# A change to a kernel

A Trainium2 kernel in raw Bass. Each change is traced through the code before it is run; then its result is given, and at the end why.

## The inputs

The reference program's inputs, by name, type and shape:

~~~text
x: float32 [128, 64, 1024]
itok_B_8_3872: int32 [128]
L0_cond_log_dt: float32 [64]
L0_cond_C: float32 [64, 64, 2]
L0_cond_log_A_real: float32 [64, 64]
L0_cond_A_imag: float32 [64, 64]
L0_cond_D: float32 [64]
L0_ffn_route_w: float32 [8, 1024]
L0_ffn_A: float32 [8, 16, 1024]
L0_ffn_Bw: float32 [8, 1024, 16]
~~~

## The kernel

This version passes the check below. Parts that the changes do not touch are left out, as marked.

~~~python
import concourse.bass as bass
import numpy as np
from concourse import mybir
from contextlib import ExitStack
F32 = mybir.dt.float32
F32R = mybir.dt.float32r
I32 = mybir.dt.int32
ALU = mybir.AluOpType
ACT = mybir.ActivationFunctionType
AX = mybir.AxisListType
P = 128
ROUND = 12582912.0
TURN = 6.283185
def conv_ffn_kernel(nc, x, lens, log_dt, Cw, log_A_real, A_imag, D, route_w, Aw, Bw, out):
    B, H, L = x.shape
    N = A_imag.shape[1]
    E, R, _ = Aw.shape
    ER = E * R
    NB = L // P
    NE = NB // 2
    Q = 2 * P
    NS = NE - 1
    NW = ER + E
    HALF = L // 2
# ... lines 25 to 27 left out
    with ctx:
        def sb(name, shape, dt=F32):
            return ctx.enter_context(nc.sbuf_tensor(name, shape, dt))
        def bank(name):
            return ctx.enter_context(nc.psum_tensor(name, [P, 512], F32))
        def sem(name):
            return ctx.enter_context(nc.semaphore(name))
        ident = sb("ident", [P, P])
        twin = sb("twin", [P, P])
        egrid = sb("egrid", [P, Q])
# ... lines 38 to 55 left out
        V, VH, VL, RHO = range(4)
# ... lines 57 to 61 left out
        RHO_PARTS = [(0, H // 8), (H // 8, 3 * H // 8), (H // 2, H // 2)]
# ... lines 63 to 80 left out
        cprod = sb("cprod", [H, 2, 2, N])
        Craw = sb("Craw", [H, 2, N])
        CA = sb("CA", [H, 2, N])
        warm = sb("warm", [P, 1])
        phase = sb("phase", [H, 2, N])
        rr = sb("rr", [H, 2 * N])
        er = sb("er", [H, 2 * N])
        sine = sb("sine", [H, 2, N])
        sine_half = sb("sine_half", [H, 2, N])
        cm1 = sb("cm1", [H, 2, N])
        xt = [sb(f"xt{s}", [P, L]) for s in range(4)]
        Xhi = [sb(f"Xhi{s}", [P, 2, HALF], F32R) for s in range(2)]
        Xlo = [sb(f"Xlo{s}", [P, 2, HALF], F32R) for s in range(2)]
        xeven = sb("xeven", [P, HALF])
        turns_h = [sb(f"turns_h{s}", [P, Q]) for s in range(2)]
        turns_t = [sb(f"turns_t{s}", [P, Q]) for s in range(2)]
        whole = [sb(f"whole{s}", [P, Q]) for s in range(2)]
        frac1 = [sb(f"frac1_{s}", [P, Q]) for s in range(2)]
        frac2 = sb("frac2", [P, Q])
        fraction = [sb(f"fraction{s}", [P, Q]) for s in range(2)]
        wave = [sb(f"wave_{s}", [P, Q]) for s in range(2)]
        wave1 = sb("wave1", [P, Q])
        Grev = [sb(f"Grev{s}", [P, Q]) for s in range(2)]
        Ghi = [sb(f"Ghi{s}", [P, Q], F32R) for s in range(4)]
        Glo = [sb(f"Glo{s}", [P, Q], F32R) for s in range(4)]
        Mx = [sb(f"Mx{s}", [P, P + 1]) for s in range(2)]
        kcol = [sb(f"kcol{s}", [P, 2]) for s in range(2)]
        Bhi = [sb(f"Bhi{s}", [P, 2, P], F32R) for s in range(2)]
        Blo = [sb(f"Blo{s}", [P, 2, P], F32R) for s in range(2)]
        Traw = [sb(f"Traw{s}", [P, Q]) for s in range(2)]
        Thi = [sb(f"Thi{s}", [P, 2, P], F32R) for s in range(2)]
        Tlo = [sb(f"Tlo{s}", [P, 2, P], F32R) for s in range(2)]
        Sf = [sb(f"Sf{s}", [P, NS * P]) for s in range(2)]
        brought = sb("brought", [P, P])
        Shi = [sb(f"Shi{s}", [P, NS * P], F32R) for s in range(2)]
        Slo = [sb(f"Slo{s}", [P, NS * P], F32R) for s in range(2)]
        Y = sb("Y", [P, 2, NE, P])
        top = sb("top", [P, 1])
        rank = sb("rank", [P, E])
        best = sb("best", [P, 1])
        gate = sb("gate", [P, E])
        wh = sb("wh", [P, ER])
        whi = [sb(f"whi{s}", [P, P], F32R) for s in range(2)]
        wlo = [sb(f"wlo{s}", [P, P], F32R) for s in range(2)]
        ost = [sb(f"ost{s}", [P, L]) for s in range(2)]
        kdram = nc.dram_tensor("kdram", [2, P + Q], F32, kind="Internal").ap()
        psX = [bank("psXe"), bank("psXo")]
        psY = [bank("psYe"), bank("psYo")]
        psS = bank("psS")
        psZ = bank("psZ")
        psO = [bank("psO0"), bank("psO1")]
        psB = psO[0][:, :].rearrange("p (j w) -> p j w", j=2)[:, :, 0:P + 1]
        psWh = psZ[:, 256:256 + P]
        in_logs = sem("in_logs")
        in_par = sem("in_par")
        in_len = sem("in_len")
        in_D = sem("in_D")
        in_rw = sem("in_rw")
        in_A = sem("in_A")
        in_B = sem("in_B")
        pad_done = sem("pad_done")
        consts = sem("consts")
        cols_set = sem("cols_set")
        zero_row = sem("zero_row")
        v_set = sem("v_set")
        phases_done = sem("phases_done")
        sines_done = sem("sines_done")
        pack1_done = sem("pack1_done")
        pack2_done = sem("pack2_done")
        exps_set = sem("exps_set")
        den_set = sem("den_set")
        rden_set = sem("rden_set")
        ca_set = sem("ca_set")
        g_set = sem("g_set")
        tabs_turned = sem("tabs_turned")
        tab_done = sem("tab_done")
        rho_done = sem("rho_done")
        mag_done = sem("mag_done")
        mask_done = sem("mask_done")
        w_turned = sem("w_turned")
        w_done = sem("w_done")
        b_turned = sem("b_turned")
        bhi_set = sem("bhi_set")
        blo_set = sem("blo_set")
        x_in = [sem(f"x_in{s}") for s in range(4)]
        k_out = [sem(f"k_out{s}") for s in range(2)]
        t_in = [sem(f"t_in{s}") for s in range(2)]
        o_out = [sem(f"o_out{s}") for s in range(2)]
        turns_done = sem("turns_done")
        whole_done = sem("whole_done")
        frac1_done = sem("frac1_done")
        frac2_done = sem("frac2_done")
        frac_done = sem("frac_done")
        wave_done = sem("wave_done")
        wave1_done = sem("wave1_done")
        grev_done = sem("grev_done")
        ghi_done = sem("ghi_done")
        glo_done = sem("glo_done")
        mx_done = sem("mx_done")
        b_mm = sem("b_mm")
        kcol_done = sem("kcol_done")
        bhi_done = sem("bhi_done")
        blo_done = sem("blo_done")
        thi_done = sem("thi_done")
        tlo_done = sem("tlo_done")
        xt_done = sem("xt_done")
        xhi_done = sem("xhi_done")
        xeven_done = sem("xeven_done")
        xlo_even = sem("xlo_even")
        xlo_odd = sem("xlo_odd")
        s_mm = sem("s_mm")
        s0_copied = sem("s0_copied")
        brought_done = sem("brought_done")
        s_carried = sem("s_carried")
        shi_done = sem("shi_done")
        slo_done = sem("slo_done")
        y_mm = sem("y_mm")
        y_masked = sem("y_masked")
        z_mm = sem("z_mm")
        top_done = sem("top_done")
        rank_done = sem("rank_done")
        best_done = sem("best_done")
        gate_done = sem("gate_done")
        wh_done = sem("wh_done")
        wh_turned = sem("wh_turned")
        whi_done = sem("whi_done")
        wlo_done = sem("wlo_done")
        up_mm = sem("up_mm")
        added = sem("added")
        block = ctx.enter_context(nc.Block())
        class Head:
            def __init__(self, n):
                self.n = n
                self.half = n // 2
                self.quarter = n // 4
                self.s2 = n % 2
                self.s4 = n % 4
                self.there = 0 <= n < H
        def is_head(h, *numbers):
            return h.n in numbers
        def exponents(eng, start, n):
            heads = slice(start, start + n)
            eng.tensor_tensor(rho16[:, heads, :],
                              tab1[:, RHO, heads].rearrange("p (h a) -> p h a", a=1).to_broadcast([P, n, G16]),
                              grid16[:, :].rearrange("p (a g) -> p a g", a=1).to_broadcast([P, n, G16]),
                              ALU.mult).then_inc(rho_done, 1)
        def need(eng, s, count):
            if count > 0:
                eng.wait_ge(s, count)
        def run_steps(step):
            for i in range(H + 1):
                step(lambda d, i=i: Head(i + d))
        def col(t, h):
            return t[:, h.n:h.n + 1]
        def eo(t, j):
            return t[:, j, :]
        @block.sync
        def _(sp):
            sp.dma_start(logs[:, 0:N], log_A_real).then_inc(in_logs, 16)
            sp.dma_start(A_im[:, :], A_imag).then_inc(in_par, 16)
            sp.dma_start(C_nat[:, :, :], Cw).then_inc(in_par, 16)
            def head_rows(t, h):
                return bass.AP(t.tensor, h.n * L, [[H * L, P], [1, L]])
            def load_x(h):
                need(sp, added, (h.n - 3) * 2)
                sp.dma_start(xt[h.s4][:, :], head_rows(x, h)).then_inc(x_in[h.s4], 16)
            def turn_kernel(h):
                need(sp, thi_done, h.n - 1)
                need(sp, tlo_done, h.n - 1)
                need(sp, kcol_done, h.n * 2 + 2)
                with nc.allow_non_contiguous_dma(reason="a column of numbers"):
                    sp.dma_start(bass.AP(kdram.tensor, h.s2 * (P + Q), [[1, P], [P, 2], [1, 1]]),
                                 kcol[h.s2][:, :].rearrange("p (j a) -> p j a", a=1)).then_inc(k_out[h.s2], 16)
                need(sp, k_out[h.s2], h.half * 16 + 16)
                sp.dma_start(Traw[h.s2][:, :],
                             bass.AP(kdram.tensor, h.s2 * (P + Q), [[1, P], [1, Q]])
                             ).then_inc(t_in[h.s2], 16)
            def store_half(h, j):
                need(sp, added, h.n * 2 + j + 1)
                half = slice(j * 512, (j + 1) * 512)
                sp.dma_start(bass.AP(out.tensor, h.n * L + j * 512, [[H * L, P], [1, 512]]),
                             ost[h.s2][:, half]).then_inc(o_out[h.s2], 16)
            def store(h):
                need(sp, added, h.n * 2 + 2)
                sp.dma_start(head_rows(out, h), ost[h.s2][:, :]).then_inc(o_out[h.s2], 16)
            def step(head):
                if head(2).there:
                    load_x(head(2))
                    turn_kernel(head(2))
                if head(-1).there and not is_head(head(-1), H - 1):
                    store(head(-1))
            load_x(Head(0))
            sp.dma_start(A_nat[:, :], Aw.rearrange("e r d -> (e r) d")).then_inc(in_A, 16)
            sp.dma_start(route_nat[:, :], route_w).then_inc(in_rw, 16)
            sp.wait_ge(zero_row, 2)
            sp.dma_start(Dcol[P - 1:P, :], D.rearrange("(a h) -> a h", a=1)).then_inc(in_D, 16)
            for s in range(2):
                sp.dma_start(kdram[s:s + 1, Q:Q + P], zeros[:, :]).then_inc(pad_done, 16)
            with nc.allow_non_contiguous_dma(reason="expert rows of 16"):
                for e in range(E):
                    sp.dma_start(B_nat[:, :, e * R:(e + 1) * R],
                                 Bw[e].rearrange("(j p) r -> p j r", p=P)).then_inc(in_B, 16)
            sp.dma_start(lens_i[:, :], lens.partition_broadcast(P)).then_inc(in_len, 16)
            load_x(Head(1))
            sp.wait_ge(pad_done, 32)
            for n in range(2):
                turn_kernel(Head(n))
            run_steps(step)
            for j in range(2):
                store_half(Head(H - 1), j)
            for s in range(2):
                sp.wait_ge(o_out[s], 16 * (H // 2 + s))
                sp.wait_ge(k_out[s], 16 * (H // 2))
                sp.wait_ge(t_in[s], 16 * (H // 2))
        @block.gpsimd
        def _(pool):
            pool.memset(zeros[:, :], 0.0).then_inc(zero_row, 1)
            pool.memset(Dcol[:, :], 0.0).then_inc(zero_row, 1)
            pool.memset(ident[:, :], 0.0).then_inc(consts, 1)
            pool.memset(twin[:, :], 0.0).then_inc(consts, 1)
            pool.iota(egrid[:, :], pattern=[[-1, Q]], base=Q - 1, channel_multiplier=0,
                      allow_small_or_imprecise_dtypes=True).then_inc(consts, 1)
            pool.iota(grid16[:, :], pattern=[[-1, G16]], base=G16 - 1, channel_multiplier=0,
                      allow_small_or_imprecise_dtypes=True).then_inc(consts, 1)
            pool.iota(desc[:, :], pattern=[[-1, E]], base=E, channel_multiplier=0,
                      allow_small_or_imprecise_dtypes=True).then_inc(consts, 1)
            pool.iota(posn[:, :], pattern=[[P, NB]], base=0, channel_multiplier=1,
                      allow_small_or_imprecise_dtypes=True).then_inc(consts, 1)
            pool.wait_ge(consts, 6)
            pool.affine_select(out=ident[:, :], in_=ident[:, :], compare_op=ALU.not_equal, fill=1.0,
                               base=0, pattern=[[-1, P]], channel_multiplier=1).then_inc(consts, 1)
            pool.affine_select(out=twin[:, :], in_=twin[:, :], compare_op=ALU.not_equal, fill=1.0,
                               base=N, pattern=[[-1, P]], channel_multiplier=1).then_inc(consts, 1)
            pool.wait_ge(consts, 8)
# ... lines 315 to 321 left out
            def over(t):
                return t.rearrange("h (a n) -> h a n", a=1).to_broadcast([H, 2, N])
            pool.wait_ge(in_par, 32)
            pool.tensor_tensor(sq[:, 1, :], Ai, Ai, ALU.mult).then_inc(g_set, 1)
# ... lines 326 to 340 left out
            def turn_parts(h):
                need(pool, whole_done, h.n + 1)
                need(pool, frac2_done, h.n - 1)
                pool.tensor_tensor(frac1[h.s2][:, :], whole[h.s2][:, :], turns_h[h.s2][:, :],
                                   ALU.subtract).then_inc(frac1_done, 1)
# ... lines 346 to 362 left out
            def g_lo(h):
                need(pool, ghi_done, h.n + 1)
                need(pool, y_mm, (h.n - 3) * 2)
                pool.tensor_tensor(Glo[h.s4][:, :], Grev[h.s2][:, ::-1], Ghi[h.s4][:, :].bitcast(F32),
                                   ALU.subtract).then_inc(glo_done, 1)
            def t_lo(h):
                need(pool, thi_done, h.n + 1)
                need(pool, y_mm, (h.n - 1) * 2)
                pool.tensor_tensor(Tlo[h.s2][:, :, :].rearrange("p a b -> p (a b)"), Traw[h.s2][:, ::-1],
                                   Thi[h.s2][:, :, :].rearrange("p a b -> p (a b)").bitcast(F32),
                                   ALU.subtract).then_inc(tlo_done, 1)
            def x_lo(h):
                need(pool, xeven_done, h.n + 1)
                need(pool, y_mm, (h.n - 1) * 2)
                pool.tensor_tensor(Xlo[h.s2][:, 0, :], xeven[:, :], Xhi[h.s2][:, 0, :].bitcast(F32),
                                   ALU.subtract).then_inc(xlo_even, 1)
            def s_lo(h):
                need(pool, shi_done, h.n + 1)
                need(pool, y_mm, (h.n - 1) * 2)
                pool.tensor_tensor(Slo[h.s2][:, :], Sf[h.s2][:, :], Shi[h.s2][:, :].bitcast(F32),
                                   ALU.subtract).then_inc(slo_done, 1)
            def step(head):
                if head(0).there and not is_head(head(0), 0):
                    s_lo(head(0))
                if head(1).there:
                    x_lo(head(1))
                if head(3).there:
                    g_table(head(3))
                if head(1).there:
                    t_lo(head(1))
                if head(3).there:
                    g_lo(head(3))
                if head(4).there:
                    turn_parts(head(4))
            first = [Head(n) for n in range(4)]
            turn_parts(first[0])
            x_lo(first[0])
# ... lines 400 to 413 left out
        def _(act):
            with nc.allow_non_contiguous_dma(reason="64 numbers"):
                act.dma_start(logs[:, N:N + 1], log_dt.rearrange("(h a) -> h a", a=1)).then_inc(in_logs, 16)
            act.wait_ge(cols_set, 2)
            act.activation(warm[:, :], quarter[:, :], ACT.Sin)
            def turns(h):
                need(act, frac1_done, h.n - 1)
                need(act, whole_done, h.n - 1)
                act.activation(turns_h[h.s2][:, :], egrid[:, :], ACT.Identity,
                               scale=col(tab1[:, VH, :], h), bias=quarter[:, :]).then_inc(turns_done, 1)
                act.activation(turns_t[h.s2][:, :], egrid[:, :], ACT.Identity,
                               scale=col(tab1[:, V, :], h), bias=quarter[:, :]).then_inc(turns_done, 1)
            def sines(h):
                need(act, frac_done, h.n + 1)
                need(act, wave1_done, h.n - 1)
                act.activation(wave[h.s2][:, :], fraction[h.s2][:, :], ACT.Sin, scale=TURN).then_inc(wave_done, 1)
            def g_hi(h):
                need(act, grev_done, h.n + 1)
                need(act, y_mm, (h.n - 3) * 2)
                act.activation(Ghi[h.s4][:, :], Grev[h.s2][:, ::-1], ACT.Copy).then_inc(ghi_done, 1)
            def m_matrix(h):
                need(act, b_mm, h.n - 1)
                for j, table in enumerate((M0, M1)):
                    act.activation(Mx[h.s2][:, j * N:(j + 1) * N], twin[:, j * N:(j + 1) * N], ACT.Copy,
                                   scale=col(tab2[:, table, :], h)).then_inc(mx_done, 1)
                act.activation(Mx[h.s2][:, P:P + 1], col(tab2[:, CK, :], h), ACT.Copy).then_inc(mx_done, 1)
            def b_hi(h):
                need(act, b_mm, h.n + 1)
                need(act, k_out[h.s2], h.half * 16)
                act.activation(kcol[h.s2][:, 0:1], psB[:, 0, P:P + 1], ACT.Copy).then_inc(kcol_done, 1)
                act.activation(kcol[h.s2][:, 1:2], psB[:, 1, P:P + 1], ACT.Identity,
                               bias=Dcol[:, h.n:h.n + 1]).then_inc(kcol_done, 1)
                need(act, s_mm, h.n - 1)
                act.activation(Bhi[h.s2][:, :, :], psB[:, :, 0:P], ACT.Copy).then_inc(bhi_done, 1)
            def t_hi(h):
                need(act, t_in[h.s2], h.half * 16 + 16)
                need(act, y_mm, (h.n - 1) * 2)
                act.activation(Thi[h.s2][:, :, :].rearrange("p a b -> p (a b)"), Traw[h.s2][:, ::-1],
                               ACT.Copy).then_inc(thi_done, 1)
            def x_hi(h, j):
                need(act, xt_done, h.n * 2 + j + 1)
                need(act, y_mm, (h.n - 1) * 2)
                act.activation(eo(Xhi[h.s2], j), psX[j][:, :], ACT.Copy).then_inc(xhi_done, 1)
            def x_even(h):
                need(act, xlo_even, h.n)
                act.activation(xeven[:, :], psX[0][:, :], ACT.Copy).then_inc(xeven_done, 1)
            def first_state(h):
                need(act, s_mm, h.n + 1)
                need(act, shi_done, h.n - 1)
                need(act, slo_done, h.n - 1)
                act.activation(Sf[h.s2][:, 0:P], psS[:, 0:P], ACT.Copy).then_inc(s0_copied, 1)
            def s_hi(h):
                need(act, s_carried, h.n * 2 + 2)
                need(act, y_mm, (h.n - 1) * 2)
                act.activation(Shi[h.s2][:, :], Sf[h.s2][:, :], ACT.Copy).then_inc(shi_done, 1)
            def w_hi(h):
                need(act, wh_turned, h.n + 1)
                need(act, up_mm, (h.n - 1) * 2)
                act.activation(whi[h.s2][:, :], psWh, ACT.Copy).then_inc(whi_done, 1)
            def step(head):
                if head(0).there and not is_head(head(0), 0):
                    first_state(head(0))
                if head(4).there:
                    turns(head(4))
                if head(3).there:
                    m_matrix(head(3))
                if head(1).there and not is_head(head(0), 0):
                    x_hi(head(1), 0)
                    x_hi(head(1), 1)
                if head(0).there and not is_head(head(0), 0):
                    s_hi(head(0))
                if head(1).there and not is_head(head(0), 0):
                    x_even(head(1))
                if head(2).there:
                    b_hi(head(2))
                if head(3).there:
                    sines(head(3))
                if head(1).there:
                    t_hi(head(1))
                if head(-1).there:
                    w_hi(head(-1))
                if head(3).there:
                    g_hi(head(3))
            first = [Head(n) for n in range(4)]
            x_hi(first[0], 0)
            x_hi(first[0], 1)
            x_even(first[0])
            act.wait_ge(tabs_turned, 1)
            act.activation(tab1[:, :, :], psY[0][:, 0:4 * H].rearrange("p (t h) -> p t h", h=H),
                           ACT.Copy).then_inc(tab_done, 1)
            act.wait_ge(phases_done, 1)
            act.activation(sine[:, :, :], phase[:, :, :], ACT.Sin, scale=TURN).then_inc(sines_done, 1)
            act.activation(sine_half[:, :, :], phase[:, :, :], ACT.Sin, scale=TURN / 2).then_inc(sines_done, 1)
            act.wait_ge(consts, 10)
            act.wait_ge(tab_done, 1)
            turns(first[0])
            act.wait_ge(rho_done, 3)
            act.activation(magP[:, :, :], rho16[:, :, :], ACT.Exp, scale=float(G16)).then_inc(mag_done, 1)
            act.activation(magQ[:, :, :], rho16[:, :, :], ACT.Exp).then_inc(mag_done, 1)
            sines(first[0])
            act.wait_ge(tabs_turned, 2)
            act.activation(tab2[:, :, :], psY[1][:, 0:5 * H].rearrange("p (t h) -> p t h", h=H),
                           ACT.Copy).then_inc(tab_done, 1)
            act.wait_ge(tab_done, 2)
            m_matrix(first[0])
            turns(first[1])
            m_matrix(first[1])
            act.wait_ge(in_D, 16)
            b_hi(first[0])
            sines(first[1])
            turns(first[2])
            g_hi(first[0])
            b_hi(first[1])
            g_hi(first[1])
            for j in range(2):
                act.wait_ge(b_turned, j + 1)
                act.activation(Bw_hi[:, j * 512:(j + 1) * 512], psY[j][:, :],
                               ACT.Copy).then_inc(bhi_set, 1)
            t_hi(first[0])
            first_state(first[0])
            sines(first[2])
            m_matrix(first[2])
            x_hi(first[1], 0)
            x_hi(first[1], 1)
            x_even(first[1])
            turns(first[3])
            s_hi(first[0])
            g_hi(first[2])
            run_steps(step)
        @block.vector
        def _(dve):
            count = [0]
            def link(ins, but=0):
                count[0] += 1
                ins.then_inc(v_set, 1)
                dve.wait_ge(v_set, count[0] - but)
            TS, TT, STT = dve.tensor_scalar, dve.tensor_tensor, dve.scalar_tensor_tensor
            LOG2E, LN2_HI, LN2_LO = 1.4426950408889634, 0.693359375, -2.12194440e-4
            TAYLOR = (1 / 720, 1 / 120, 1 / 24, 1 / 6, 0.5, 1.0)
            def horner(p, r, c):
                return STT(p, p, c, r, ALU.add, ALU.mult)
            v, k, r, p, t = (ex[:, j, 0:N + 1] for j in range(5))
            dve.memset(quarter[0:N, :], -0.25).then_inc(cols_set, 1)
            dve.memset(quarter[N:P, :], 0.0).then_inc(cols_set, 1)
            dve.wait_ge(in_logs, 32)
            link(TS(v, logs[:, :], 88.0, -87.0, ALU.min, ALU.max))
            link(TS(k, v, LOG2E, ROUND, ALU.mult, ALU.add))
            link(TS(k, k, ROUND, None, ALU.subtract))
# ... lines 562 to 586 left out
            link(TS(V0, w[:, :], inv, None, ALU.mult), 1)
            link(TS(v, rr[:, :], 88.0, -87.0, ALU.min, ALU.max), 1)
            link(dve.tensor_copy(w12[:, :], w[:, :]), 1)
            link(TS(k, v, LOG2E, ROUND, ALU.mult, ALU.add), 1)
# ... lines 591 to 619 left out
            link(TS(t.bitcast(I32), t.bitcast(I32), 23, None, ALU.logical_shift_left), 1)
            TS(phase[:, :, :], phase[:, :, :], 0.5, -0.5, ALU.min, ALU.max).then_inc(phases_done, 1)
            dve.wait_ge(v_set, count[0])
            link(STT(er[:, :], p, 1.0, t, ALU.add, ALU.mult), 1)
# ... lines 624 to 631 left out
            def over(t):
                return t.rearrange("h (a n) -> h a n", a=1).to_broadcast([H, 2, N])
            def whole_turns(h):
                need(dve, turns_done, h.n * 2 + 2)
                need(dve, frac1_done, h.n - 1)
                dve.tensor_scalar(whole[h.s2][:, :], turns_t[h.s2][:, :], ROUND, ROUND,
                                  ALU.add, ALU.subtract).then_inc(whole_done, 1)
            def fractions(h):
                need(dve, frac1_done, h.n + 1)
                need(dve, frac_done, h.n)
                dve.scalar_tensor_tensor(frac2[:, :], egrid[:, :], col(tab1[:, VL, :], h), frac1[h.s2][:, :],
                                         ALU.mult, ALU.add).then_inc(frac2_done, 1)
            def clamp(h):
                need(dve, frac2_done, h.n + 1)
                need(dve, wave_done, h.n - 1)
                dve.tensor_scalar(fraction[h.s2][:, :], frac2[:, :], -0.5, 0.5,
                                  ALU.max, ALU.min).then_inc(frac_done, 1)
            def x_lo(h):
                need(dve, xhi_done, h.n * 2 + 2)
                need(dve, y_mm, (h.n - 1) * 2)
                dve.tensor_tensor(eo(Xlo[h.s2], 1), psX[1][:, :], eo(Xhi[h.s2], 1).bitcast(F32),
                                  ALU.subtract).then_inc(xlo_odd, 1)
            def largest(h):
                need(dve, z_mm, h.n + 1)
                need(dve, gate_done, h.n)
                dve.reduce_max(top[:, :], psZ[:, 0:E], axis=AX.X).then_inc(top_done, 1)
            def first_largest(h):
                need(dve, top_done, h.n + 1)
                dve.scalar_tensor_tensor(rank[:, :], psZ[:, 0:E], top[:, :], desc[:, :],
                                         ALU.is_equal, ALU.mult).then_inc(rank_done, 1)
            def first_best(h):
                need(dve, rank_done, h.n + 1)
                dve.reduce_max(best[:, :], rank[:, :], axis=AX.X).then_inc(best_done, 1)
            def gates(h):
                need(dve, best_done, h.n + 1)
                need(dve, wh_done, h.n)
                dve.tensor_scalar(gate[:, :], rank[:, :], best[:, :], top[:, :],
                                  ALU.is_equal, ALU.mult).then_inc(gate_done, 1)
            def gated(h):
                need(dve, gate_done, h.n + 1)
                need(dve, wh_turned, h.n)
                dve.tensor_tensor(wh[:, :].rearrange("p (e r) -> p e r", r=R),
                                  psZ[:, E:NW].rearrange("p (e r) -> p e r", r=R),
                                  gate[:, :].rearrange("p (e a) -> p e a", a=1)
                                  .to_broadcast([P, E, R]), ALU.mult).then_inc(wh_done, 1)
            def carry(h):
                need(dve, s0_copied, h.n + 1)
                for j in range(NS - 1):
                    need(dve, s_carried, h.n * 2 + j)
                    old, new = slice(j * P, (j + 1) * P), slice((j + 1) * P, (j + 2) * P)
                    for to, fr in ((slice(0, N), slice(N, P)), (slice(N, P), slice(0, N))):
                        dve.scalar_tensor_tensor(brought[to, :], Sf[h.s2][fr, old],
                                                 tab2[fr, BR, h.n:h.n + 1], psS[to, new],
                                                 ALU.mult, ALU.add).then_inc(brought_done, 1)
                    need(dve, brought_done, h.n * 4 + j * 2 + 2)
                    dve.scalar_tensor_tensor(Sf[h.s2][:, new], Sf[h.s2][:, old], col(tab2[:, LR, :], h),
                                             brought[:, :], ALU.mult, ALU.add).then_inc(s_carried, 1)
            def b_lo(h):
                need(dve, bhi_done, h.n + 1)
                need(dve, s_mm, h.n - 1)
                dve.tensor_tensor(Blo[h.s2][:, :, :], psB[:, :, 0:P], Bhi[h.s2][:, :, :].bitcast(F32),
                                  ALU.subtract).then_inc(blo_done, 1)
            def w_lo(h):
                need(dve, whi_done, h.n + 1)
                need(dve, up_mm, (h.n - 1) * 2)
                dve.tensor_tensor(wlo[h.s2][:, :], psWh, whi[h.s2][:, :].bitcast(F32),
                                  ALU.subtract).then_inc(wlo_done, 1)
            def cut(h, j):
                need(dve, y_mm, h.n * 2 + j + 1)
                need(dve, z_mm, h.n)
                dve.tensor_tensor(Y[:, j, :, :].rearrange("p a b -> p (a b)"), psY[j][:, :],
                                  mask[:, j, :, :].rearrange("p a b -> p (a b)"),
                                  ALU.mult).then_inc(y_masked, 1)
            def add(h, j):
                need(dve, up_mm, h.n * 2 + j + 1)
                need(dve, x_in[h.s4], h.quarter * 16 + 16)
                need(dve, o_out[h.s2], h.half * 16)
                half = slice(j * 512, (j + 1) * 512)
                dve.tensor_tensor(ost[h.s2][:, half], psO[j][:, :], xt[h.s4][:, half],
                                  ALU.add).then_inc(added, 1)
            def step(head):
                if head(0).there:
                    carry(head(0))
                if is_head(head(0), 0):
                    whole_turns(head(3))
                    x_lo(head(1))
                if head(-1).there:
                    largest(head(-1))
                if head(3).there:
                    fractions(head(3))
                if head(-1).there:
                    first_largest(head(-1))
                if head(3).there:
                    clamp(head(3))
                if head(-1).there:
                    first_best(head(-1))
                    gates(head(-1))
                    gated(head(-1))
                if head(1).there and not is_head(head(0), 0):
                    x_lo(head(1))
                if head(2).there:
                    b_lo(head(2))
                if head(-1).there:
                    w_lo(head(-1))
                if head(4).there:
                    whole_turns(head(4))
                if head(0).there:
                    cut(head(0), 0)
                    cut(head(0), 1)
                if head(-1).there:
                    add(head(-1), 0)
                    add(head(-1), 1)
            first = [Head(n) for n in range(4)]
            dve.wait_ge(v_set, count[0])
            dve.wait_ge(sines_done, 2)
# ... lines 747 to 773 left out
            dve.wait_ge(w_turned, 1)
            dve.tensor_copy(Wt[:, 0:4, E:NW], psZ[:, :].rearrange("p (c w) -> p c w", w=P)).then_inc(w_done, 1)
            dve.tensor_copy(Wt[:, 4:8, E:NW], psO[1][:, :].rearrange("p (c w) -> p c w", w=P)).then_inc(w_done, 1)
            dve.tensor_copy(Wt[:, :, 0:E], psS[:, 0:NB * E].rearrange("p (c w) -> p c w", w=E)).then_inc(w_done, 1)
# ... lines 778 to 781 left out
            for c in range(NB):
                TS(mask[:, c % 2, c // 2, :], lens_f[:, :], posn[:, c:c + 1], None,
                   ALU.is_gt).then_inc(mask_done, 1)
            b_lo(first[1])
            fractions(first[2])
            clamp(first[2])
            for j in range(2):
                dve.wait_ge(bhi_set, j + 1)
                TT(Bw_lo[:, j * 512:(j + 1) * 512], psY[j][:, :],
                   Bw_hi[:, j * 512:(j + 1) * 512].bitcast(F32), ALU.subtract).then_inc(blo_set, 1)
            dve.wait_ge(mask_done, NB)
            dve.wait_ge(tab_done, 2)
            run_steps(step)
        @block.tensor
        def _(pe):
            def three(dst, pairs, first, last):
                n = 3 * len(pairs)
                i = 0
                for (ah, al), (bh, bl) in pairs:
                    for a, b in ((ah, bh), (ah, bl), (al, bh)):
                        mm = pe.matmul(dst, a, b, start=first and i == 0, stop=last and i == n - 1,
                                       skip_group_check=True)
                        i += 1
                return mm
            def turn_x(h, j):
                need(pe, x_in[h.s4], h.quarter * 16 + 16)
                need(pe, *((xlo_odd, h.n) if j else (xeven_done, h.n)))
                for c in range(NE):
                    at = (2 * c + j) * P
                    last = pe.transpose(psX[j][:, c * P:(c + 1) * P], xt[h.s4][:, at:at + P], ident[:, :])
                last.then_inc(xt_done, 1)
            def project(h, j):
                need(pe, y_masked, h.n * 2 + j + 1)
                if j == 0:
                    need(pe, wlo_done, h.n)
                for c in range(NE):
                    last = pe.matmul(psZ[:, 0:NW], Y[:, j, c, :], Wt[:, 2 * c + j, :],
                                     start=(j == 0 and c == 0), stop=(j == 1 and c == NE - 1),
                                     skip_group_check=True)
                if j == 1:
                    last.then_inc(z_mm, 1)
            def bring(h):
                need(pe, xhi_done, h.n * 2 + 2)
                need(pe, xlo_even, h.n + 1)
                need(pe, xlo_odd, h.n + 1)
                need(pe, bhi_done, h.n + 1)
                need(pe, blo_done, h.n + 1)
                need(pe, s_carried, h.n * 2)
                w = NS * P
                three(psS[:, 0:w],
                      [((Bhi[h.s2][:, j, :], Blo[h.s2][:, j, :]), (Xhi[h.s2][:, j, 0:w], Xlo[h.s2][:, j, 0:w]))
                       for j in range(2)], True, True).then_inc(s_mm, 1)
            def inputs(h):
                need(pe, added, (h.n - 3) * 2 - 1)
                need(pe, blo_done, h.n)
                need(pe, mx_done, h.n * 3 + 3)
                need(pe, grev_done, h.n + 1)
                for j in range(2):
                    last = pe.matmul(psB[:, j, :], Grev[h.s2][:, j * P:(j + 1) * P],
                                     Mx[h.s2][:, :], start=True, stop=True, skip_group_check=True)
                last.then_inc(b_mm, 1)
            def within(h, j):
                need(pe, thi_done, h.n + 1)
                need(pe, tlo_done, h.n + 1)
                T = [(Thi[h.s2][:, j, :], Tlo[h.s2][:, j, :]) for j in range(2)]
                X = [(Xhi[h.s2][:, j, :], Xlo[h.s2][:, j, :]) for j in range(2)]
                if is_head(h, 0):
                    pe.wait_ge(blo_set, j + 1)
                need(pe, y_masked, h.n * 2 - 1 + j)
                three(psY[j][:, :], [(T[0], X[j])] + [(T[1], X[0])] * j, True, False)
            def from_states(h):
                need(pe, shi_done, h.n + 1)
                need(pe, slo_done, h.n + 1)
                need(pe, glo_done, h.n + 1)
                for j in range(2):
                    G = tuple(g[h.s4][:, j * P:(j + 1) * P] for g in (Ghi, Glo))
                    three(psY[j][:, P:512], [(G, (Shi[h.s2][:, :], Slo[h.s2][:, :]))],
                          False, True).then_inc(y_mm, 1)
            def turn_wh(h):
                need(pe, wh_done, h.n + 1)
                need(pe, wlo_done, h.n)
                pe.transpose(psWh, wh[:, :], ident[:, :]).then_inc(wh_turned, 1)
            def up(h, ahead):
                need(pe, whi_done, h.n + 1)
                need(pe, wlo_done, h.n + 1)
                if ahead.there:
                    need(pe, blo_done, ahead.n + 1)
                for j in range(2):
                    need(pe, added, h.n * 2 - 1 + j)
                    half = slice(j * 512, (j + 1) * 512)
                    three(psO[j][:, :], [((whi[h.s2][:, :], wlo[h.s2][:, :]),
                                          (Bw_hi[:, half], Bw_lo[:, half]))],
                          True, True).then_inc(up_mm, 1)
            def step(head):
                if head(0).there:
                    bring(head(0))
                if head(-1).there:
                    project(head(-1), 0)
                    project(head(-1), 1)
                if head(1).there:
                    turn_x(head(1), 0)
                    turn_x(head(1), 1)
                if head(2).there and not is_head(head(0), 0):
                    inputs(head(2))
                if head(0).there:
                    within(head(0), 0)
                    within(head(0), 1)
                if is_head(head(0), 0):
                    inputs(head(2))
                if head(-1).there:
                    turn_wh(head(-1))
                if head(0).there:
                    from_states(head(0))
                if head(-1).there:
                    up(head(-1), head(2))
            def turn_tables(pack, bank_, n):
                for t in range(n):
                    last = pe.transpose(bank_[:, t * H:(t + 1) * H],
                                        pack[:, t, :, :].rearrange("h a n -> h (a n)"), ident[0:H, 0:H])
                last.then_inc(tabs_turned, 1)
            first = [Head(n) for n in range(2)]
            pe.wait_ge(consts, 10)
            turn_x(first[0], 0)
            turn_x(first[0], 1)
            pe.wait_ge(pack1_done, 1)
            turn_tables(pack1, psY[0], 4)
            pe.wait_ge(in_A, 16)
            pe.wait_ge(in_rw, 16)
            for c in range(NB):
                cols = slice((c % 4) * P, (c % 4 + 1) * P)
                pe.transpose((psO[1] if c // 4 else psZ)[:, cols], A_nat[:, c * P:(c + 1) * P], ident[:, :])
            for c in range(NB):
                last = pe.transpose(psS[:, c * E:(c + 1) * E], route_nat[:, c * P:(c + 1) * P],
                                    ident[0:E, 0:E])
            last.then_inc(w_turned, 1)
            pe.wait_ge(pack2_done, 2)
            turn_tables(pack2, psY[1], 5)
            inputs(first[0])
            pe.wait_ge(in_B, 16 * E)
            for c in range(NB):
                cols = slice((c % 4) * P, (c % 4 + 1) * P)
                if c % 4 == 0:
                    pe.wait_ge(tab_done, c // 4 + 1)
                last = pe.transpose(psY[c // 4][:, cols], B_nat[:, c, :], ident[:, :])
                if c % 4 == 3:
                    last.then_inc(b_turned, 1)
            inputs(first[1])
            pe.wait_ge(w_done, 3)
            run_steps(step)
_INS = ['x', 'itok_B_8_3872', 'L0_cond_log_dt', 'L0_cond_C', 'L0_cond_log_A_real', 'L0_cond_A_imag',
        'L0_cond_D', 'L0_ffn_route_w', 'L0_ffn_A', 'L0_ffn_Bw']
def kernel(**inputs):
    import numpy as _np
    import concourse.bacc as _bacc
    from concourse import mybir as _mybir
    from concourse.bass_utils import run_bass_kernel_spmd as _run
    nc = _bacc.Bacc("TRN2", target_bir_lowering=False, num_devices=1)
    arrays, args = {}, []
    for name in _INS:
        a = _np.ascontiguousarray(inputs[name])
        arrays[f"in_{name}_dram"] = a
        args.append(nc.dram_tensor(f"in_{name}_dram", a.shape, _mybir.dt.from_np(a.dtype), kind="ExternalInput").ap())
    shape = inputs['x'].shape
    args.append(nc.dram_tensor("out_0_dram", shape, _mybir.dt.float32, kind="ExternalOutput").ap())
    conv_ffn_kernel(nc, *args)
    r = _run(nc, [arrays], core_ids=[0])
    return r.results[0]["out_0_dram"]
~~~

## The check

Each version is built for the chip and then run in the instruction-level simulator with its race detector on. The run must end, and the outputs must be finite and agree with the reference within bounds. A version can fail by a data race, a semaphore race, a deadlock, NaN or inf, wrong values, a read of memory that it has not written, or a refusal by the build. The simulator fills memory that was never written with NaN and refuses most reads of bytes that still belong to an earlier tile.

## Change 1, to the kernel above

~~~diff
--- before.py
+++ after.py
@@ -105,6 +105,7 @@
         Glo = [sb(f"Glo{s}", [P, Q], F32R) for s in range(4)]
         Mx = [sb(f"Mx{s}", [P, P + 1]) for s in range(2)]
         kcol = [sb(f"kcol{s}", [P, 2]) for s in range(2)]
+        krow = [sb(f"krow{s}", [2, P]) for s in range(2)]
         Bhi = [sb(f"Bhi{s}", [P, 2, P], F32R) for s in range(2)]
         Blo = [sb(f"Blo{s}", [P, 2, P], F32R) for s in range(2)]
         Traw = [sb(f"Traw{s}", [P, Q]) for s in range(2)]
@@ -131,6 +132,8 @@
         psO = [bank("psO0"), bank("psO1")]
         psB = psO[0][:, :].rearrange("p (j w) -> p j w", j=2)[:, :, 0:P + 1]
         psWh = psZ[:, 256:256 + P]
+        def psK(h):
+            return psX[h.n][0:2, 0:P] if h.n < 2 else psZ[0:2, 384:384 + P]
         in_logs = sem("in_logs")
         in_par = sem("in_par")
         in_len = sem("in_len")
@@ -179,6 +182,8 @@
         mx_done = sem("mx_done")
         b_mm = sem("b_mm")
         kcol_done = sem("kcol_done")
+        k_turned = sem("k_turned")
+        krow_done = sem("krow_done")
         bhi_done = sem("bhi_done")
         blo_done = sem("blo_done")
         thi_done = sem("thi_done")
@@ -244,13 +249,14 @@
             def load_x(h):
                 need(sp, added, (h.n - 3) * 2)
                 sp.dma_start(xt[h.s4][:, :], head_rows(x, h)).then_inc(x_in[h.s4], 16)
-            def turn_kernel(h):
+            def write_kernel(h):
+                need(sp, krow_done, h.n + 1)
+                need(sp, t_in[h.s2], h.half * 16)
+                sp.dma_start(bass.AP(kdram.tensor, h.s2 * (P + Q), [[P, 2], [1, P]]),
+                             krow[h.s2][:, :]).then_inc(k_out[h.s2], 16)
+            def skew_kernel(h):
                 need(sp, thi_done, h.n - 1)
                 need(sp, tlo_done, h.n - 1)
-                need(sp, kcol_done, h.n * 2 + 2)
-                with nc.allow_non_contiguous_dma(reason="a column of numbers"):
-                    sp.dma_start(bass.AP(kdram.tensor, h.s2 * (P + Q), [[1, P], [P, 2], [1, 1]]),
-                                 kcol[h.s2][:, :].rearrange("p (j a) -> p j a", a=1)).then_inc(k_out[h.s2], 16)
                 need(sp, k_out[h.s2], h.half * 16 + 16)
                 sp.dma_start(Traw[h.s2][:, :],
                              bass.AP(kdram.tensor, h.s2 * (P + Q), [[1, P], [1, Q]])
@@ -266,7 +272,8 @@
             def step(head):
                 if head(2).there:
                     load_x(head(2))
-                    turn_kernel(head(2))
+                    write_kernel(head(2))
+                    skew_kernel(head(2))
                 if head(-1).there and not is_head(head(-1), H - 1):
                     store(head(-1))
             load_x(Head(0))
@@ -284,7 +291,8 @@
             load_x(Head(1))
             sp.wait_ge(pad_done, 32)
             for n in range(2):
-                turn_kernel(Head(n))
+                write_kernel(Head(n))
+                skew_kernel(Head(n))
             run_steps(step)
             for j in range(2):
                 store_half(Head(H - 1), j)
@@ -439,12 +447,16 @@
                 act.activation(Mx[h.s2][:, P:P + 1], col(tab2[:, CK, :], h), ACT.Copy).then_inc(mx_done, 1)
             def b_hi(h):
                 need(act, b_mm, h.n + 1)
-                need(act, k_out[h.s2], h.half * 16)
+                need(act, k_turned, h.n - 1)
                 act.activation(kcol[h.s2][:, 0:1], psB[:, 0, P:P + 1], ACT.Copy).then_inc(kcol_done, 1)
                 act.activation(kcol[h.s2][:, 1:2], psB[:, 1, P:P + 1], ACT.Identity,
                                bias=Dcol[:, h.n:h.n + 1]).then_inc(kcol_done, 1)
                 need(act, s_mm, h.n - 1)
                 act.activation(Bhi[h.s2][:, :, :], psB[:, :, 0:P], ACT.Copy).then_inc(bhi_done, 1)
+            def k_row(h):
+                need(act, k_turned, h.n + 1)
+                need(act, k_out[h.s2], h.half * 16)
+                act.activation(krow[h.s2][:, :], psK(h), ACT.Copy).then_inc(krow_done, 1)
             def t_hi(h):
                 need(act, t_in[h.s2], h.half * 16 + 16)
                 need(act, y_mm, (h.n - 1) * 2)
@@ -488,6 +500,8 @@
                     b_hi(head(2))
                 if head(3).there:
                     sines(head(3))
+                if head(2).there:
+                    k_row(head(2))
                 if head(1).there:
                     t_hi(head(1))
                 if head(-1).there:
@@ -520,10 +534,12 @@
             m_matrix(first[1])
             act.wait_ge(in_D, 16)
             b_hi(first[0])
+            k_row(first[0])
             sines(first[1])
             turns(first[2])
             g_hi(first[0])
             b_hi(first[1])
+            k_row(first[1])
             g_hi(first[1])
             for j in range(2):
                 act.wait_ge(b_turned, j + 1)
@@ -806,6 +822,8 @@
             def turn_x(h, j):
                 need(pe, x_in[h.s4], h.quarter * 16 + 16)
                 need(pe, *((xlo_odd, h.n) if j else (xeven_done, h.n)))
+                if is_head(h, 1):
+                    pe.wait_ge(krow_done, j + 1)
                 for c in range(NE):
                     at = (2 * c + j) * P
                     last = pe.transpose(psX[j][:, c * P:(c + 1) * P], xt[h.s4][:, at:at + P], ident[:, :])
@@ -814,6 +832,7 @@
                 need(pe, y_masked, h.n * 2 + j + 1)
                 if j == 0:
                     need(pe, wlo_done, h.n)
+                    need(pe, krow_done, min(h.n + 3, H))
                 for c in range(NE):
                     last = pe.matmul(psZ[:, 0:NW], Y[:, j, c, :], Wt[:, 2 * c + j, :],
                                      start=(j == 0 and c == 0), stop=(j == 1 and c == NE - 1),
@@ -840,6 +859,14 @@
                     last = pe.matmul(psB[:, j, :], Grev[h.s2][:, j * P:(j + 1) * P],
                                      Mx[h.s2][:, :], start=True, stop=True, skip_group_check=True)
                 last.then_inc(b_mm, 1)
+            def turn_k(h):
+                need(pe, kcol_done, h.n * 2 + 2)
+                need(pe, krow_done, h.n)
+                if h.n < 2:
+                    need(pe, *((xlo_odd, 1) if h.n else (xeven_done, 1)))
+                need(pe, wh_done, h.n - 2)
+                need(pe, wlo_done, h.n - 3)
+                pe.transpose(psK(h), kcol[h.s2][:, :], ident[:, :]).then_inc(k_turned, 1)
             def within(h, j):
                 need(pe, thi_done, h.n + 1)
                 need(pe, tlo_done, h.n + 1)
@@ -888,6 +915,8 @@
                     within(head(0), 1)
                 if is_head(head(0), 0):
                     inputs(head(2))
+                if head(2).there:
+                    turn_k(head(2))
                 if head(-1).there:
                     turn_wh(head(-1))
                 if head(0).there:
@@ -917,6 +946,7 @@
             pe.wait_ge(pack2_done, 2)
             turn_tables(pack2, psY[1], 5)
             inputs(first[0])
+            turn_k(first[0])
             pe.wait_ge(in_B, 16 * E)
             for c in range(NB):
                 cols = slice((c % 4) * P, (c % 4 + 1) * P)
@@ -926,6 +956,7 @@
                 if c % 4 == 3:
                     last.then_inc(b_turned, 1)
             inputs(first[1])
+            turn_k(first[1])
             pe.wait_ge(w_done, 3)
             run_steps(step)
 _INS = ['x', 'itok_B_8_3872', 'L0_cond_log_dt', 'L0_cond_C', 'L0_cond_log_A_real', 'L0_cond_A_imag',
~~~

### Trace

1. The diff, hunk by hunk.
- New SBUF `krow[s]`, shape [2, P].
- `psK(h)`: `psX[h.n][0:2, 0:P]` for heads 0 and 1, `psZ[0:2, 384:512]` afterwards.
- New semaphores `k_turned`, `krow_done`.
- SP: `turn_kernel` splits into `write_kernel` (`krow` to `kdram`) and `skew_kernel` (`kdram` to `Traw`); step and prologue call both.
- ACT `b_hi`: the `k_out` wait becomes `k_turned >= h.n - 1`.
- ACT: new `k_row` (`psK` to `krow`), called in the step and twice in the prologue.
- PE `turn_x` and `project` gain `krow_done` waits.
- PE: new `turn_k` (transpose `kcol` into `psK`), called in the step after `within`, and twice in the prologue.

2. Layout. The old DMA put `kcol[p, j]` at offset `p + P*j`. The transpose gives `psK[j, p]`, and `[[P, 2], [1, P]]` puts `krow[j, p]` at `j*P + p`. The addresses agree. The pad at `Q:Q+P` = 256:384 stays untouched. `kcol` is [128, 2] fp32, the identity [128, 128], the output [2, 128] at partition 0, the form of `turn_tables`. `psWh` is 256:384; `wh` is transposed into P columns with `ident[:, :]`, and `Wt[:, 0:4, E:NW]` takes width P, so ER = 128 and NW = 128 + E. `psK` at 384:512 is clear of both by columns but shares the bank and quadrant 0.

3. `kcol` and `krow` reuse. `b_hi(n)` overwrites slot n%2, last read by `turn_k(n-2)`, which brings `k_turned` to n-1; that is the wait. `turn_k(n)` waits `kcol_done >= 2n+2`, both writes. `k_row(n)` waits `k_turned >= n+1` and `k_out[s2] >= 16*half`: head 2 needs 16, the write of head 0. `write_kernel(n)` waits `krow_done >= n+1`. Each buffer is written before its first read.

4. `kdram` and the DMA counts. `write_kernel(2)` waits `t_in[0] >= 16`, the skew read of head 0. `skew_kernel` waits for its own write, `half*16+16`. Can a later DMA help meet a count? The next `k_out[s2]` DMA is issued only after `t_in[s2]` shows the skew finished, which followed the earlier write. One DMA per semaphore is in flight, and the final totals `16*(H//2)` hold.

5. `psX` borrowed in the prologue. `turn_k(0)` writes `psX[0]` after `xeven_done >= 1`. `x_hi(0,0)` also read that bank and has no direct wait. It precedes `x_even(0)` on ACT, and `kcol_done >= 2` comes from `b_hi(0)`, later still; the Trainium skill's page "PSUM — Partial Sum Buffer" gives the ScalarE queue as strict FIFO. This rests on the same pattern as `turn_x(h, 0)`, whose covering wait is the increment on the last reader of the bank, `x_even`. `turn_k(1)` waits `xlo_odd >= 1`; DVE `x_lo(0)` itself waited `xhi_done >= 2`, so both readers of `psX[1]` and `x_hi(0,0)` are done. `turn_x(1, j)` waits `krow_done >= j+1` before overwriting. The position of DVE's `x_lo(first[0])` is left out.

6. Prologue waits. PE: `inputs(0)`, `turn_k(0)`, B transposes, `inputs(1)`, `turn_k(1)`. ACT: `b_hi(0)`, `k_row(0)`, `sines(1)`, `turns(2)`, `g_hi(0)`, `b_hi(1)`, `k_row(1)`. `inputs(1)` needs `blo_done >= 1`, `mx_done >= 6` and `grev_done >= 2`; `sines(1)` now sits behind `k_row(0)`, which needs only `turn_k(0)`, issued before `inputs(1)`. The B transposes wait `in_B`; SP issues those DMAs before `write_kernel(0)`. `turn_k(1)` needs `xlo_odd >= 1`, which depends only on ACT's first two copies unless the hidden DVE lines place it late; after line 781 no `x_lo(first[0])` is printed, so it stands earlier than `b_lo(first[1])`, the `Bw_lo` lines and the steps. No printed cycle. `g_table` and the Pool prologue are partly left out.

7. `psZ` in the prologue. DVE copies all of `psZ` into `Wt`; PE waits `w_done >= 3` before step 0, where `turn_k(2)` first writes `psZ`. Closed.

8. `psZ` in step i, PE order: `project(i-1)`, `turn_k(i+2)`, `turn_wh(i-1)`.
- `turn_k(i+2)` against DVE's reads for head i-1: it waits `wh_done >= i`, which is `gated(i-1)`, the end of the chain `largest`, `first_largest`, `first_best`, `gates`, `gated`. For i = 0 the count is 0 and no project exists; for i = 1, `turn_k(3)` waits 1.
- against `w_lo(i-2)`: `wlo_done >= i-1`, and `w_lo` waited for `w_hi`.
- against `k_row(i+1)`: `krow_done >= i+2`.
- `project(h)` runs in step h+1; the last `k_row` before it is head h+2, count h+3, capped at H. The wait matches. Its `start=True` clears bits only, and `psK` has been read.
- `gated(i-1)` is done before `turn_k`, and a transpose clearing bits harms no open group, since `project` ended at `z_mm`.

9. `turn_wh(i-1)` against `k_row(i+2)`: do a PE write and an ACT read meet in one bank? `turn_k(i+2)` increments `k_turned` to i+3, which releases `act.activation(krow..., psK(h), ...)`, a read of `psZ[0:2, 384:512]`. The next PE instruction is `pe.transpose(psWh, ...)`, writing `psZ[:, 256:384]` on all 128 partitions, quadrant 0 included. Its waits are `wh_done >= i` and `wlo_done >= i-1`, unchanged by the diff and both already met by `turn_k`. No `krow_done` wait stands there; the last one PE saw was i+2, one short of the i+3 that `k_row(i+2)` gives. In the other direction, `k_row` waits only `k_turned` and `k_out`; ACT first waits `wh_turned >= i` in `w_hi(i-1)`, two calls after `k_row`. Step 1: `turn_k(3)` makes `k_turned` 4, `k_row(3)` reads, `turn_wh(0)` writes with `wh_done >= 1`. Nothing orders them. The same PSUM page says any two engines on one bank and quadrant collide, at disjoint columns too, and that guards must go by bank. The pair repeats for i = 1 up to H-3; at i = 0 there is no `turn_wh`, and from i = H-2 no `turn_k`.

10. Steady-state deadlock. `turn_k(i+2)` needs `b_hi(i+2)`, which needs `inputs(i+2)`, earlier on PE; ACT's `x_hi(i+1)` needs `turn_x`, also earlier. But `within(i)` precedes `turn_k` and needs `t_hi(i)`, from ACT step i-1. `gated(i-1)` on DVE needs `carry(i)`, `clamp(i+3)` and `project`; `carry` needs `first_state(i)`, early on ACT. `clamp(i+3)` needs `wave_done >= i+2`, from an earlier step. `project(i-1)` needs `k_row(i+1)`, step i-1. At i = 0, `inputs(2)` comes before `turn_k(2)`. SP's `store(i-1)` follows `write_kernel(i+2)`, and `k_row(i+2)` needs nothing from `added` of step i. `load_x(i+2)` needs `added >= 2(i-1)`, step i-1. No cycle appears.

11. `w_lo(i-1)` against `k_row(i+2)`: DVE waits `whi_done >= i`, and `w_hi` follows `k_row` in ACT's FIFO, so those readers are kept apart.

12. Weighing. Layout, counts and wait graph hold. The unordered pair in step 9, the PE write of `psWh` and the ACT read of `psK` in bank `psZ`, lacks an ordering on every schedule and is first met in step 1 of the loop. The bytes are disjoint, so values could survive if the detector judged by address alone. The forecast is a PSUM bank conflict reported as a data race.

Verdict before the run: it fails with a data race (chance of passing: 22 in 100).

### Result

The version failed with a data race.

~~~text
PsumBankConflict: PSUM bank conflict (core 0): Activation READ(psZ) and the earlier PE WRITE(psZ) both use PSUM bank 5, partitions 0-31, and nothing orders them: the earlier instruction is PE instruction #114 and engine Activation is only synchronized with PE instructions through #113.
Prior Instruction I-9005 :  PE Matmult wait:S[wh_done]>=1 out=[dt.float32@psZ_set+256:[[512, 128], [1, 128]]] in=[dt.float32@ident_set:[[128, 128], [1, 128]], dt.float32@wh_set:[[128, 128], [1, 128]]] start_tensor_calc=True stop_tensor_calc=True is_transpose=True tile_size=(128, 128) tile_position=(0, 0)  update:S[wh_turned]++1
Current Instruction I-2411 : ACT Activation wait:S[k_out1]>=16 out=[dt.float32@krow1_set:[[128, 2], [1, 128]]] in=[dt.float32@psZ_set+384:[[512, 2], [1, 128]], 0, 1, 0] func=ActivationFunctionType.Copy  update:S[krow_done]++1
~~~

## Trying a fix

Step 9 already found this fault. Activation I-2411, reading psZ at 384 into krow1, is `k_row(3)`; PE I-9005, instruction #114, is `turn_wh(0)`, unordered in bank 5, partitions 0-31. `turn_wh` needs a `krow_done` wait, capped at `H`.

~~~diff
--- before.py
+++ after.py
@@ -886,4 +886,5 @@
                           False, True).then_inc(y_mm, 1)
             def turn_wh(h):
+                need(pe, krow_done, min(h.n + 4, H))
                 need(pe, wh_done, h.n + 1)
                 need(pe, wlo_done, h.n)
~~~

In step i, `turn_wh(i-1)` now waits `krow_done >= i+3`, the count of `k_row(i+2)`, so the read ends before PE writes `psZ`. The cap fits the last heads. The risk is a deadlock: `k_row(i+2)` stands behind `s_hi(i)`, `b_hi(i+2)` and `sines(i+3)`, which need `carry(i)`, `inputs(i+2)` and `clamp(i+3)`, none of them after `turn_wh(i-1)`. A fault in left-out lines remains possible, but a pass is likely. Chance of passing: 91 in 100.

The patched version passed the check.

The pass confirms the added order: `turn_wh(i-1)` now comes after `k_row(i+2)`, and no deadlock shows; the patched version was not run on a chip. The patch cures the fault. It gives up the overlap of that read with `turn_wh` and the PE work queued behind it. Calling `turn_wh(head(-1))` before `turn_k(head(2))` is another place to mend, not run.

## Why change 1 failed

The rule comes from the message and from the Trainium skill's page "PSUM — Partial Sum Buffer", which agree: two engines must not use one bank and quadrant at once, even at disjoint columns.

Before the change, ACT's only printed read of `psZ` was in `w_hi`, guarded by `need(act, wh_turned, h.n + 1)`.

By that page a chip would be harmed wherever the two accesses overlap: it raises `PSUM_COLLISION`, and colliding readers mostly get wrong data (not run).

The trace in hindsight. Step 9 decided it. Its numbers hold on recount: `k_turned` 4, `wh_done >= 1`, last `krow_done` wait i+2 against the needed i+3, and the range i = 1 to H-3. The result settles the doubt in step 12, "if the detector judged by address alone": the checker judges by bank and quadrant. Steps 5 and 6 rested on left-out lines (the place of DVE's `x_lo(first[0])`, `g_table`, the Pool prologue). The patched version keeps those lines and passes in the simulator. The trace named no second fault, and the run shows none.

To carry over. When a change puts a new PSUM region into spare columns of a bank already in use, list every access to that bank and quadrant by another engine. Check especially the PE write issued right after the one whose semaphore releases the new reader.
